# A change to a kernel

A Trainium2 kernel in raw Bass. Each change is traced through the code before it is run; then its result is given, and at the end why.

## The inputs

From the reference program:

~~~python
kernel_name = 'mk_gnn_preln_d4_gnn_r8_c2b613'
~~~

The reference program's inputs, by name, type and shape:

~~~text
x: float32 [1250, 512]
src: int32 [20000]
dst: int32 [20000]
edge_type_2: int32 [20000]
edge_weight: float32 [20000]
node_vec: float32 [1250]
L0_gnn_basis1: float32 [30, 512, 512]
L0_gnn_att1: float32 [2, 30]
L0_gnn_gate_w1: float32 [2, 512, 1]
L0_gnn_root1: float32 [512, 512]
L0_gnn_bias1: float32 [512]
L0_gnn_basis2: float32 [30, 512, 512]
L0_gnn_att2: float32 [2, 30]
L0_gnn_gate_w2: float32 [2, 512, 1]
L0_gnn_root2: float32 [512, 512]
L0_gnn_bias2: float32 [512]
L1_gnn_W0_1: float32 [512, 512]
L1_gnn_W1_1: float32 [512, 512]
L1_gnn_b1: float32 [512]
L1_gnn_W0_2: float32 [512, 512]
L1_gnn_W1_2: float32 [512, 512]
L1_gnn_b2: float32 [512]
L2_gnn_Ws_self: float32 [3, 512, 512]
L2_gnn_Ws_neigh: float32 [3, 512, 512]
L2_gnn_bs: float32 [3, 512]
L3_gnn_W: float32 [4, 512, 128]
L3_gnn_a: float32 [4, 256]
~~~

## The kernel

This version passes the check below. Parts that the changes do not touch are left out, as marked.

~~~python
from contextlib import ExitStack
import numpy as np
import concourse.bass as bass
from concourse import mybir
F32 = mybir.dt.float32
BF16 = mybir.dt.bfloat16
I32 = mybir.dt.int32
ALU = mybir.AluOpType
ACT = mybir.ActivationFunctionType
AX = mybir.AxisListType
NODES, H, EDGES, HEADS, LAT = 1250, 512, 20000, 4, 128
P = 125
NT = NODES // P
KT = H // 128
EC = EDGES // P
BUCKETS = NT * NT
CAP = 256
SLOTS = BUCKETS * CAP
CHUNKS = SLOTS // 128
BASES = 30
LN_EPS = 1e-5
NEG = -3.0e38
SLOPE = 0.2
RGCN0, RGCN1, CONV0, CONV1, SAGE0, SAGE1, SAGE2, GAT = range(8)
LAYERS = [RGCN0, RGCN1, CONV0, CONV1, SAGE0, SAGE1, SAGE2]
def is_rgcn(l):
    return l in (RGCN0, RGCN1)
def is_conv(l):
    return l in (CONV0, CONV1)
def is_sage(l):
    return l in (SAGE0, SAGE1, SAGE2)
def act_groups(l):
    return 3 if is_rgcn(l) else 1
def vec_groups(l):
    return 0 if l == GAT else 1
def build(nc, a, out):
    ctx = ExitStack()
    with ctx:
        def sb(name, shape, dt=F32):
            return ctx.enter_context(nc.sbuf_tensor(name, shape, dt))
        def sem(name):
            return ctx.enter_context(nc.semaphore(name))
        def scratch(name, shape, dt):
            return nc.dram_tensor(name, shape, dt, kind="Internal").ap()
# ... lines 45 to 56 left out
        selfs = big[:, 12500:].rearrange("p (t f) -> p t f", t=NT)
        running = big[0:P, 0:BUCKETS * EC].rearrange("p (b c) -> p b c", b=BUCKETS)
        zr = sb("zr", [128, 15360])
        parts = zr[:, :].bitcast(BF16).rearrange("p (r s k f) -> p r s k f", r=2, s=3, k=NT)
# ... lines 61 to 76 left out
        edges = sb("edges", [128, 2240])
# ... lines 78 to 95 left out
        iota_c = sb("iota_c", [128, 128], BF16)
        ones_bf = sb("ones_bf", [128, EC], BF16)
        att = sb("att", [128, 2, 2 * BASES])
        gate_w = sb("gate_w", [128, 2, KT, 2])
# ... lines 100 to 104 left out
        eps = sb("eps", [128, 1])
        fullest = sb("fullest", [128, 1])
        overflow = sb("overflow", [128, 1], I32)
        ps = ctx.enter_context(nc.psum_tensor("ps", [128, 8, 512], F32))
        const_ready = sem("const_ready")
# ... lines 110 to 117 left out
        scattered = sem("scattered")
        overflow_ready = sem("overflow_ready")
        raw_ready = sem("raw_ready")
        raw_step = sem("raw_step")
        chunk_hot = sem("chunk_hot")
        chunk_used = sem("chunk_used")
        row_stored = sem("row_stored")
# ... lines 125 to 189 left out
        def slab(n):
            return big[0:P, 6250 + 1250 * (n % 4):6250 + 1250 * (n % 4) + 1250]
# ... lines 192 to 205 left out
        before = rk[0:P, 1860:1960]
# ... lines 207 to 214 left out
        def overflowed(eng):
            eng.wait_ge(overflow_ready, 1)
            return eng.value_load(overflow[0:1, 0:1], min_val=0, max_val=1)
        def rest_tiles_before(l):
            return NT * sum(not is_conv(m) for m in range(l))
        def rest_before(l):
            n = NT * sum(2 if is_rgcn(m) else 1 if is_sage(m) else 0 for m in range(l))
            return n + (NT if l > SAGE0 else 0)
        def rows(ap2d, t):
            return ap2d[t * P:(t + 1) * P, :]
        def z_before(l, kind):
            return NT * sum(kind(m) for m in range(l))
        def agg_before(l):
            return NT * l
        def splits_before(l):
            return NT * sum(2 if is_rgcn(m) else 1 if is_sage(m) else 0 for m in range(l))
        def loads_before(l):
            return sum(4 if is_rgcn(m) or m == GAT else 3 for m in range(l))
        def wait_tiles(eng, n):
            if n <= NT * GAT:
                eng.wait_ge(zvec_mm, n)
            else:
                eng.wait_ge(zact_mm, z_before(GAT, act_groups) + n - NT * GAT)
        NBAS = 2 * BASES
        @block.sync
        def _(sp):
# ... lines 241 to 244 left out
            for n in range(NBAS):
# ... lines 246 to 248 left out
                sp.dma_start(basis_ring[:, n % 4],
                             a["L0_gnn_basis1"][b].rearrange("(k p) f -> p k f", p=128)[:, 2 * kh:2 * kh + 2, :]
                             ).then_inc(basis_in[n % 4], 16)
            sp.wait_ge(scattered, 16 * EC)
            general = overflowed(sp)
            with sp.If(general == 0):
                sp.dma_start(table, table_d.rearrange("(p j) f -> p j f", p=128)).then_inc(table_in, 16)
                for qd in range(NT):
                    sp.wait_ge(pair_act, 5 * (qd + 1))
                    sp.dma_start(weight_d[qd], stage_w[0:P, qd % 2].rearrange("p k c -> p (k c)")).then_inc(stage_out[qd % 2], 16)
                    sp.dma_start(count_d[:, qd, :], stage_c[0:P, qd % 2].rearrange("p k c -> p (k c)")).then_inc(stage_out[qd % 2], 16)
                for n in range(2):
                    sp.wait_ge(stage_out[n], 16 * NT)
            with sp.Else():
                for n, name in enumerate(("src", "dst", "edge_type_2")):
                    sp.dma_start(raw_in[:, n * EC:(n + 1) * EC].bitcast(I32), a[name].rearrange("(p c) -> p c", p=P)).then_inc(raw_ready, 16)
                sp.dma_start(raw_in[:, 3 * EC:], a["edge_weight"].rearrange("(p c) -> p c", p=P)).then_inc(raw_ready, 16)
                with sp.Fori(0, NT) as qd:
                    sp.wait_ge(pair_vec, 5 * qd + 6)
                    sp.dma_start(weight_d[bass.ds(qd, 1)].rearrange("o p n -> p (o n)"), stage_w[0:P, 0].rearrange("p k c -> p (k c)")).then_inc(row_stored, 16)
                    sp.dma_start(total_d[:, bass.ds(qd, 1), :].rearrange("p o n -> p (o n)"), stage_w[0:P, 1].rearrange("p k c -> p (k c)")).then_inc(row_stored, 16)
                    sp.dma_start(count_d[:, bass.ds(qd, 1), :].rearrange("p o n -> p (o n)"), stage_c[0:P, 0].rearrange("p k c -> p (k c)")).then_inc(row_stored, 16)
                    sp.dma_start(count_rest_d[:, bass.ds(qd, 1), :].rearrange("p o n -> p (o n)"), stage_c[0:P, 1].rearrange("p k c -> p (k c)")).then_inc(row_stored, 16)
                    for r in range(2):
                        sp.dma_start(typed_rest_d[:, r, bass.ds(qd, 1), :].rearrange("p o n -> p (o n)"), rest_row[:, r, :]).then_inc(row_stored, 16)
                sp.wait_ge(row_stored, 96 * NT)
            def load_rests(l, src):
                wait_tiles(sp, NT * (l + 1))
                rels = 2 if is_rgcn(l) else 1
                for n in range(NT * rels if l != SAGE0 else 2 * NT):
                    t, r = divmod(n % NT if l == SAGE0 else n, rels)
                    if rest_before(l) + n:
                        sp.wait_ge(rest_used, rest_before(l) + n)
                    sp.dma_start(rest_slab, src(r, t)).then_inc(rest_in, 16)
            def typed_rest(r, t):
                return typed_rest_d[:, r, :, t * P:(t + 1) * P]
            def count_rest(r, t):
                return count_rest_d[:, t, :].rearrange("p (k c) -> p k c", k=NT)
# ... lines 287 to 325 left out
            def load_head_rows(h):
                if h >= 2:
                    sp.wait_ge(expd, NT * (h - 1))
                for v in range(2):
                    sp.dma_start(head_rows[:, h % 2, v, :], rows_d[1, 4 * v + h].partition_broadcast(128)).then_inc(headrow_in[h % 2], 16)
# ... lines 331 to 346 left out
        def _(pool):
# ... lines 348 to 384 left out
            def load_x(q, src):
                if q >= 2:
                    pool.wait_ge(x_ready, q - 1)
                if q - 2 >= NT:
                    pool.wait_ge(x_stored[q % 2], 16 * ((q - 2) // 2 - NT // 2 + 1))
                pool.dma_start(xin[0:P, q % 2], src).then_inc(x_in[q % 2], 16)
# ... lines 391 to 396 left out
            pool.wait_ge(slots_ready, 1)
            for c in range(EC):
                pool.indirect_dma_start(table_d, bass.IndirectOffsetOnAxis(slot[:, c:c + 1], 0), rec[:, c, :], None,
                                        bounds_check=SLOTS - 1, oob_is_err=False).then_inc(scattered, 16)
            for l in LAYERS:
# ... lines 402 to 408 left out
                    def load(t):
                        load_x(NT * (blk + 1) + t, rows(a["x"] if blk == 0 else x_d[blk - 1], t))
                        if l == CONV1:
                            pool.dma_start(hin[0:P, t % 2], rows(hin_d, t)).then_inc(hin_in[t % 2], 16)
# ... lines 413 to 445 left out
        def _(pe):
            pe.wait_ge(const_ready, 6)
            def prefix_product():
                pe.wait_ge(totals_ready, 1)
                pe.matmul(ps[0:P, 4, 0:BUCKETS], lhsT=tri[0:P, 0:P], rhs=totals, start=True, stop=True)
                pe.matmul(ps[:, 4, 128:128 + BUCKETS], lhsT=ones_f[0:P, :], rhs=totals, start=True, stop=True).then_inc(prefix_ready, 1)
# ... lines 452 to 464 left out
            def transpose_tile(l, t):
                g = NT * l + t
                pe.wait_ge(h_ready, g + 1)
                if g >= 2:
                    pe.wait_ge(hT_ready, g - 1)
                for k in range(KT):
                    last = pe.transpose(ps[:, g % 2, k * P:(k + 1) * P], h_all[0:P, t, k * 128:(k + 1) * 128], ident[0:P, 0:P])
                last.then_inc(transposed, 1)
            def product(bank, l, t, w):
                g = NT * l + t
                for k in range(KT):
                    last = pe.matmul(bank, lhsT=hT[:, g % 2, k, :], rhs=w(k), start=(k == 0), stop=(k == KT - 1))
                return last
            def act_bank(q):
                if q >= 2:
                    pe.wait_ge(zact_out, q - 1)
                return ps[0:P, 2 + q % 2, :]
            def vec_bank(q):
                if q >= 2:
                    pe.wait_ge(zvec_out, q - 1)
                return ps[0:P, 4 + q % 2, :]
            def weight_products(l):
                pe.wait_ge(weights_in, 16 * loads_before(l + 1))
                if l == RGCN0:
                    pe.wait_ge(combined_out, 2)
                if l == RGCN1:
                    pe.wait_ge(w2_ready, 1)
                transpose_tile(l, 0)
                for t in range(NT):
                    if t + 1 < NT:
                        transpose_tile(l, t + 1)
                    pe.wait_ge(hT_ready, NT * l + t + 1)
                    qa = z_before(l, act_groups) + act_groups(l) * t
                    if is_rgcn(l):
                        product(act_bank(qa)[:, 0:2], l, t, lambda k: gate_w[:, l % 2, k, :]).then_inc(zact_mm, 1)
                        for r in range(2):
                            product(act_bank(qa + 1 + r), l, t, lambda k: wts[:, r, k, :]).then_inc(zact_mm, 1)
                    else:
                        last = product(act_bank(qa), l, t, lambda k: wts[:, 0, k, :])
                        last.then_inc(zact_mm, 1)
                    if l != GAT:
                        qv = z_before(l, vec_groups) + t
                        last = product(vec_bank(qv), l, t, lambda k: wts[:, 2, k, :])
                        last.then_inc(zvec_mm, 1)
            def aggregate(l):
                if is_rgcn(l) or is_sage(l):
                    pe.wait_ge(split_done, splits_before(l + 1))
                else:
                    pe.wait_ge(zact_out, z_before(l + 1, act_groups))
                if l == SAGE0:
                    pe.wait_ge(deg_out, 1)
                if not is_conv(l):
                    with pe.If(general != 0):
                        rels = 2 if is_rgcn(l) else 1
                        if l:
                            pe.wait_ge(agg_out, agg_before(l))
                        first = rest_before(l) + (NT if l == SAGE0 else 0)
                        for t in range(NT):
                            if rest_tiles_before(l) + t:
                                pe.wait_ge(rest_out, rest_tiles_before(l) + t)
                            for r in range(rels):
                                pe.wait_ge(rest_in, 16 * (first + t * rels + r + 1))
                                for k in range(NT):
                                    for s in range(3):
                                        last = pe.matmul(ps[0:P, 6, :], lhsT=rest_slab[:, k, :], rhs=parts[0:P, r, s, k, :],
                                                         start=(r == 0 and k == 0 and s == 0),
                                                         stop=(r == rels - 1 and k == NT - 1 and s == 2))
                                last.then_inc(rest_used, 1)
                        pe.wait_ge(rest_out, rest_tiles_before(l) + NT)
                for t in range(NT):
                    g = NT * l + t
                    if g >= 2:
                        pe.wait_ge(agg_out, g - 1)
                    bank = ps[0:P, 6 + g % 2, :]
                    if is_conv(l):
                        n = (l - CONV0) * NT + t
                        pe.wait_ge(slab_in[n % 4], 16 * (n // 4 + 1))
                        for k in range(NT):
                            last = pe.matmul(bank, lhsT=slab(n)[:, k * P:(k + 1) * P], rhs=zfull[0:P, k, :],
                                             start=(k == 0), stop=(k == NT - 1))
                    else:
                        rels = 2 if is_rgcn(l) else 1
                        for r in range(rels):
                            for k in range(NT):
                                lhsT = adj[0:P, r, k, t * P:(t + 1) * P] if is_rgcn(l) else adj[0:P, 0, t, k * P:(k + 1) * P]
                                for s in range(3):
                                    last = pe.matmul(bank, lhsT=lhsT, rhs=parts[0:P, r, s, k, :],
                                                     start=(r == 0 and k == 0 and s == 0),
                                                     stop=(r == rels - 1 and k == NT - 1 and s == 2))
                    last.then_inc(agg_mm, 1)
            weight_products(RGCN0)
            pe.wait_ge(zact_out, z_before(RGCN1, act_groups))
            pe.wait_ge(zvec_out, z_before(RGCN1, vec_groups))
            general = overflowed(pe)
            with pe.If(general == 0):
                for b in range(BUCKETS):
                    pe.wait_ge(hot_typed, b + 1)
                    if b >= 8 and b % 2 == 0:
                        pe.wait_ge(pair_act, b // 2 - 3)
                        pe.wait_ge(pair_vec, b // 2 - 3)
                    for v, (left, right) in enumerate((((1,), (0,)), ((5,), (0,)), ((0,), (1,)), ((0,), (2, 3, 4)))):
                        for j in range(2):
                            n = (2 * b + j) % 8
                            for i, rr in enumerate(right):
                                last = pe.matmul(ps[:, b % 8, v * P:(v + 1) * P], lhsT=onehots[:, n, left[0], :],
                                                 rhs=onehots[:, n, rr, 0:P], start=(j == 0 and i == 0),
                                                 stop=(j == 1 and i == len(right) - 1))
                    last.then_inc(hot_used, 1)
                pe.wait_ge(pair_act, BUCKETS // 2)
                pe.wait_ge(pair_vec, BUCKETS // 2)
            with pe.Else():
                with pe.Fori(0, NT) as qd:
                    with pe.Fori(0, NT // 2) as qp:
                        pe.wait_ge(pair_vec, 5 * qd + qp + 1)
                        for bb in range(2):
                            def chunk(c, first, last_one):
                                pe.wait_ge(chunk_hot, (10 * qd + 2 * qp + bb) * EC + c + 1)
                                for v, (left, right) in enumerate((((1, 0), (0,)), ((0, 5), (0,)), ((0, 0), (1,)), ((0, 0), (2, 3, 4)))):
                                    for rr in right:
                                        last = pe.matmul(ps[:, bb, v * P:(v + 1) * P], lhsT=onehots[0:P, left[0], left[1], :],
                                                         rhs=onehots[0:P, 0, rr, 0:P], start=first and v == 0,
                                                         stop=last_one, skip_group_check=True)
                                last.then_inc(chunk_used, 1)
                            chunk(0, True, False)
                            with pe.Fori(1, EC - 1) as c:
                                chunk(c, False, False)
                            chunk(EC - 1, False, True)
                pe.wait_ge(pair_vec, BUCKETS // 2 + 1)
            aggregate(RGCN0)
            for l in LAYERS[1:]:
                weight_products(l)
                if l == SAGE0:
                    pe.wait_ge(count_in, 16)
                    pe.wait_ge(agg_out, agg_before(SAGE0))
                    for t in range(NT):
                        for k in range(NT):
                            last = pe.matmul(ps[0:P, 6, t:t + 1], lhsT=adj[0:P, 0, t, k * P:(k + 1) * P], rhs=ones_bf[0:P, 0:1],
                                             start=(k == 0), stop=(k == NT - 1))
                    last.then_inc(deg_mm, 1)
                    with pe.If(general != 0):
                        for t in range(NT):
                            pe.wait_ge(rest_in, 16 * (rest_before(l) + t + 1))
                            for k in range(NT):
                                last = pe.matmul(ps[0:P, 7, t:t + 1], lhsT=rest_slab[:, k, :], rhs=ones_bf[0:P, 0:1],
                                                 start=(k == 0), stop=(k == NT - 1))
                            last.then_inc(rest_used, 1)
                aggregate(l)
            weight_products(GAT)
            for n in range(2):
                pe.wait_ge(score_ready, NT if n == 0 else NT + 1)
                if n == 0:
                    pe.wait_ge(agg_out, agg_before(GAT))
                pe.transpose(ps[0:8 * NT, 6, 0:P], (score if n == 0 else score2)[0:P].rearrange("p t v -> p (t v)"),
                             ident[0:P, 0:P]).then_inc(score_tr, 1)
            pe.wait_ge(zact_out, z_before(GAT + 1, act_groups))
            pe.wait_ge(score_row, 2)
            pe.wait_ge(gat_in, 2)
            for h in range(HEADS):
                for k in range(NT):
                    pe.wait_ge(attn, h * NT + k + 1)
                    if k == 0 and h >= 2:
                        pe.wait_ge(head_out, h - 1)
                    for t in range(NT):
                        last = pe.matmul(ps[0:P, 4 * (h % 2) + t // 3, (t % 3) * (LAT + 1):(t % 3 + 1) * (LAT + 1)],
                                         lhsT=attn_t[0:P, (h * NT + k) % 2, t * P:(t + 1) * P], rhs=hh[0:P, k, h, :],
                                         start=(k == 0 and t % 3 == 0), stop=(k == NT - 1), skip_group_check=True)
                    last.then_inc(attn_used, 1)
        @block.scalar
        def _(act):
            act.wait_ge(const_ready, 6)
            act.wait_ge(att_in, 32)
            def copy_half(kh):
                act.wait_ge(basis_used, BASES * (kh + 1))
                for r in range(2):
                    last = act.activation(wts[:, r, 2 * kh:2 * kh + 2, :], ps[:, 2 * r:2 * r + 2, :], ACT.Copy)
                last.then_inc(combined_out, 1)
            def std(q):
                act.wait_ge(var_ready, q + 1)
                act.activation(mv[0:P, 2:3], mv[0:P, 1:2], ACT.Sqrt, bias=eps[0:P, :]).then_inc(std_ready, 1)
            for n in range(NBAS):
                b = n % BASES
                if n >= 2:
                    act.wait_ge(basis_used, n - 1)
                if n == BASES:
                    copy_half(0)
                for r in range(2):
                    last = act.activation(diag[:, 2 * (n % 2) + r, :], ident[:, :], ACT.Copy,
                                          scale=att[:, 0, r * BASES + b:r * BASES + b + 1])
                last.then_inc(diag_ready, 1)
            copy_half(1)
            for t in range(NT):
                std(t)
            def copy_hT(l, t):
                g = NT * l + t
                act.wait_ge(transposed, g + 1)
                if g >= 2:
                    wait_tiles(act, g - 1)
                act.activation(hT[:, g % 2].rearrange("p k c -> p (k c)"), ps[:, g % 2, 0:KT * P], ACT.Copy).then_inc(hT_ready, 1)
            def empty_groups(l):
                s = splits_before(l)
                copy_hT(l, 0)
                for t in range(NT):
                    if t + 1 < NT:
                        copy_hT(l, t + 1)
                    q = z_before(l, act_groups) + act_groups(l) * t
                    if is_rgcn(l):
                        act.wait_ge(zact_mm, q + 1)
                        act.activation(gates[0:P, t % 2, :], ps[0:P, 2 + q % 2, 0:2], ACT.Sigmoid).then_inc(zact_out, 1)
                        act.wait_ge(zact_out, q + 1)
                        q += 1
                    for r in range(2 if is_rgcn(l) else 1):
                        act.wait_ge(zact_mm, q + 1)
                        bank = ps[0:P, 2 + q % 2, :]
                        if is_conv(l):
                            act.activation(zfull[0:P, t, :], bank, ACT.Copy).then_inc(zact_out, 1)
                        elif l == GAT:
                            act.activation(hh[0:P, t, :, 0:LAT], bank.rearrange("p (h f) -> p h f", h=HEADS), ACT.Copy).then_inc(zact_out, 1)
                        else:
                            scale = gates[0:P, t % 2, r:r + 1] if is_rgcn(l) else 1.0
                            if s >= 2:
                                act.wait_ge(split_done, s - 1)
                            act.activation(zt[0:P, s % 2], bank, ACT.Copy, scale=scale)
                            act.activation(parts[0:P, r, 0, t, :], bank, ACT.Copy, scale=scale).then_inc(zact_out, 1)
                            s += 1
                        q += 1
            empty_groups(RGCN0)
            def empty_pair(m):
                qd, qp = divmod(m, NT // 2)
                act.wait_ge(hot_used, 2 * m + 2)
                bank = 2 * m % 8
                def blk(v):
                    return ps[0:P, bank:bank + 2, v * P:(v + 1) * P]
                act.activation(adj[0:P, 1, qd, 2 * qp * P:2 * (qp + 1) * P].rearrange("p (n c) -> p n c", n=2), blk(1), ACT.Copy)
                if qp == 0 and qd >= 2:
                    act.wait_ge(stage_out[qd % 2], 32 * (qd // 2))
                act.activation(stage_c[0:P, qd % 2, 2 * qp:2 * qp + 2, :], blk(2), ACT.Copy)
                act.activation(stage_w[0:P, qd % 2, 2 * qp:2 * qp + 2, :], blk(3), ACT.Copy).then_inc(pair_act, 1)
            general = overflowed(act)
            with act.If(general == 0):
                for b in range(BUCKETS):
                    act.wait_ge(hot_ready, b + 1)
                    for j in (2 * b, 2 * b + 1):
                        last = act.activation(onehots[:, j % 8, 5, :], onehots[:, j % 8, 1, :], ACT.Copy, scale=table[:, j, 2:3])
                    last.then_inc(hot_typed, 1)
                    if b % 2 and b >= 3:
                        empty_pair((b - 3) // 2)
                empty_pair(BUCKETS // 2 - 1)
            for l in LAYERS[1:]:
                empty_groups(l)
                if l in (RGCN1, CONV1, SAGE2):
                    blk0 = NT * ((RGCN1, CONV1, SAGE2).index(l) + 1)
                    for t in range(NT):
                        std(blk0 + t)
            empty_groups(GAT)
            for n in range(2):
                act.wait_ge(score_tr, n + 1)
                if n:
                    act.wait_ge(rows_stored, 16 * NT)
                act.activation(score_rows, ps[0:8 * NT, 6, 0:P], ACT.Copy).then_inc(score_row, 1)
            def below_pos(i):
                h, k = divmod(i, NT)
                if k == 0:
                    act.wait_ge(headrow_in[h % 2], 32 * (h // 2 + 1))
                if i >= 2:
                    act.wait_ge(attn, i - 1)
                act.activation(pos_t[0:P, i % 2], head_rows[0:P, h % 2, 0, :], ACT.Relu, bias=minus_dst[0:P, k, h:h + 1]).then_inc(pos_ready, 1)
            act.wait_ge(score_ready, NT + 1)
            below_pos(0)
            for i in range(HEADS * NT):
                if i + 1 < HEADS * NT:
                    below_pos(i + 1)
                act.wait_ge(below, i + 1)
                act.activation(pos_t[0:P, i % 2], pos_t[0:P, i % 2], ACT.Exp, scale=-1.0).then_inc(expd, 1)
        @block.vector
        def _(dve):
            steps = [0]
            def step(ins):
                steps[0] += 1
                ins.then_inc(dve_step, 1)
                dve.wait_ge(dve_step, steps[0])
            dve.wait_ge(const_ready, 6)
            dve.wait_ge(edge_in, 64)
            sd, quo, low = rk[0:P, 640:960], rk[0:P, 960:1280], rk[0:P, 1280:1600]
            dve.tensor_copy(sd, rk[0:P, 0:320].bitcast(I32))
            step(dve.tensor_scalar(rec[:, :, 2], rk[0:P, 320:480].bitcast(I32), 0, None, ALU.not_equal))
            step(dve.tensor_scalar(quo, sd, float(P), None, ALU.is_ge))
            for k in range(2, NT):
                step(dve.scalar_tensor_tensor(quo, sd, float(k * P), quo, ALU.is_ge, ALU.add))
            step(dve.scalar_tensor_tensor(low, quo, -float(P), sd, ALU.mult, ALU.add))
            dve.tensor_copy(rec[:, :, 0], low[:, 0:EC])
            dve.tensor_copy(rec[:, :, 1], low[:, EC:2 * EC])
            dve.tensor_copy(rec[:, :, 3], rk[0:P, 480:640])
            step(dve.scalar_tensor_tensor(bucket, quo[:, EC:2 * EC], float(NT), quo[:, 0:EC], ALU.mult, ALU.add))
            for b in range(BUCKETS):
                last = dve.tensor_scalar(hot[:, b, :], bucket, float(b), 0.0, ALU.is_equal, ALU.add, accum_out=totals[:, b:b + 1])
            last.then_inc(totals_ready, 1)
            dve.wait_ge(prefix_ready, 1)
            dve.tensor_copy(before, ps[0:P, 4, 0:BUCKETS])
            step(dve.tensor_reduce(fullest[:, :], ps[:, 4, 128:128 + BUCKETS], AX.X, ALU.max))
            dve.tensor_scalar(overflow[:, :], fullest[:, :], CAP + 0.5, None, ALU.is_ge).then_inc(overflow_ready, 1)
            for b in range(BUCKETS):
                last = dve.tensor_tensor_scan(running[:, b, :], ones_bf[0:P, :], hot[:, b, :], before[:, b:b + 1], ALU.mult, ALU.add)
            step(last)
            step(dve.tensor_tensor(running, running, hot, ALU.mult))
            step(dve.tensor_reduce(rank, running.rearrange("p b c -> p c b"), AX.X, ALU.add))
            step(dve.tensor_scalar(high, rank, 128.5, -float(128 * CHUNKS - 1), ALU.is_ge, ALU.mult))
            step(dve.scalar_tensor_tensor(high, bucket, 2.0, high, ALU.mult, ALU.add))
            step(dve.tensor_scalar(rank, rank, -1.0, float(CHUNKS), ALU.add, ALU.mult))
            step(dve.tensor_tensor(rank, rank, high, ALU.add))
            dve.tensor_copy(slot, rank).then_inc(slots_ready, 1)
            def norm_relu(q, xt, ht):
                step(dve.bn_stats(stats[0:P, :], xt))
                dve.bn_aggr(mv[0:P, 0:2], stats[0:P, :]).then_inc(var_ready, 1)
                dve.wait_ge(std_ready, q + 1)
                step(dve.reciprocal(mv[0:P, 3:4], mv[0:P, 2:3]))
                step(dve.tensor_scalar(ht, xt, mv[0:P, 0:1], mv[0:P, 3:4], ALU.subtract, ALU.mult))
                dve.tensor_scalar(ht, ht, 0.0, None, ALU.max).then_inc(h_ready, 1)
            for t in range(NT):
                dve.wait_ge(x_in[t % 2], 16 * (t // 2 + 1))
                norm_relu(t, xin[0:P, t % 2], h_all[0:P, t])
                dve.engine_nop().then_inc(x_ready, 1)
            dve.wait_ge(node_in, 16)
            def self_terms_and_splits(l):
                s = splits_before(l)
                dve.wait_ge(weights_in, 16 * loads_before(l + 1))
                for t in range(NT):
                    q = z_before(l, act_groups) + act_groups(l) * t
                    for r in range(0 if is_conv(l) else 2 if is_rgcn(l) else 1):
                        dve.wait_ge(zact_out, q + (2 if is_rgcn(l) else 1) + r)
                        step(dve.tensor_tensor(zt[0:P, s % 2], zt[0:P, s % 2], parts[0:P, r, 0, t, :], ALU.subtract))
                        step(dve.tensor_copy(parts[0:P, r, 1, t, :], zt[0:P, s % 2]))
                        dve.tensor_tensor(parts[0:P, r, 2, t, :], zt[0:P, s % 2], parts[0:P, r, 1, t, :], ALU.subtract).then_inc(split_done, 1)
                        s += 1
                    qv = z_before(l, vec_groups) + t
                    dve.wait_ge(zvec_mm, qv + 1)
                    bank = ps[0:P, 4 + qv % 2, :]
                    if is_conv(l):
                        dve.scalar_tensor_tensor(selfs[0:P, t], bank, node_scale[0:P, t:t + 1], bias[0:P, l % 2, :],
                                                 ALU.mult, ALU.add).then_inc(zvec_out, 1)
                    else:
                        dve.tensor_tensor(selfs[0:P, t], bank, bias[0:P, l % 2, :], ALU.add).then_inc(zvec_out, 1)
            def epilogue(l, t):
                g = NT * l + t
                dve.wait_ge(agg_mm, g + 1)
                bank = ps[0:P, 6 + g % 2, :]
                tmp = ht_tmp[0:P, t % 2]
                if is_sage(l):
                    ins = dve.scalar_tensor_tensor(tmp, bank, inv_deg[0:P, t:t + 1], selfs[0:P, t], ALU.mult, ALU.add)
                else:
                    ins = dve.tensor_tensor(tmp, bank, selfs[0:P, t], ALU.add)
                ins.then_inc(agg_out, 1)
                dve.wait_ge(agg_out, g + 1)
                if l in (RGCN0, CONV0, SAGE0, SAGE1):
                    dve.tensor_scalar(h_all[0:P, t], tmp, 0.0, None, ALU.max).then_inc(h_ready, 1)
                    return
                q = NT * ((RGCN1, CONV1, SAGE2).index(l) + 1) + t
                x = xin[0:P, q % 2]
                dve.wait_ge(x_in[q % 2], 16 * (q // 2 + 1))
                if l == CONV1:
                    dve.wait_ge(hin_in[t % 2], 16 * (t // 2 + 1))
                    step(dve.scalar_tensor_tensor(tmp, tmp, 0.0, hin[0:P, t % 2], ALU.max, ALU.add))
                    step(dve.scalar_tensor_tensor(x, tmp, 0.5, x, ALU.mult, ALU.add))
                else:
                    step(dve.tensor_tensor(x, x, tmp, ALU.add))
                norm_relu(q, x, h_all[0:P, t])
                dve.engine_nop().then_inc(x_ready, 1)
            def add_rests(l):
                if is_conv(l):
                    return
                rels = 2 if is_rgcn(l) else 1
                first = rest_before(l) + (NT if l == SAGE0 else 0)
                with dve.If(general != 0):
                    for t in range(NT):
                        dve.wait_ge(rest_used, first + (t + 1) * rels)
                        if is_sage(l):
                            dve.scalar_tensor_tensor(selfs[0:P, t], ps[0:P, 6, :], inv_deg[0:P, t:t + 1], selfs[0:P, t], ALU.mult, ALU.add).then_inc(rest_out, 1)
                        else:
                            dve.tensor_tensor(selfs[0:P, t], ps[0:P, 6, :], selfs[0:P, t], ALU.add).then_inc(rest_out, 1)
                    dve.wait_ge(rest_out, rest_tiles_before(l) + NT)
            self_terms_and_splits(RGCN0)
            def all_edges():
                dve.wait_ge(raw_ready, 64)
                started = [0]
                def first(ins):
                    started[0] += 1
                    ins.then_inc(raw_step, 1)
                    dve.wait_ge(raw_step, started[0])
                wbf, wrest = ht_tmp[0:P, 0, 0:EC // 2].bitcast(BF16), ht_tmp[0:P, 1, 0:EC]
                w = raw_in[:, 3 * EC:]
                first(dve.tensor_copy(raw_node.rearrange("p v c -> p (v c)"), raw_in[:, 0:2 * EC].bitcast(I32)))
                first(dve.tensor_scalar(raw_type[:, 0, :], raw_in[:, 2 * EC:3 * EC].bitcast(I32), 0, None, ALU.is_equal))
                first(dve.tensor_scalar(raw_type[:, 1, :], raw_in[:, 2 * EC:3 * EC].bitcast(I32), 0, None, ALU.not_equal))
                first(dve.tensor_scalar(tile_base, iota_c[0:P, 0:NT], float(P), None, ALU.mult))
                first(dve.tensor_copy(wbf, w))
                first(dve.tensor_copy(raw_w[:, 0, :], wbf))
                first(dve.tensor_tensor(wrest, w, raw_w[:, 0, :], ALU.subtract))
                first(dve.tensor_copy(wbf, wrest))
                first(dve.tensor_copy(raw_w[:, 1, :], wbf))
                first(dve.tensor_tensor(raw_w[:, 2, :], wrest, raw_w[:, 1, :], ALU.subtract))
                per_pair = 4 + 3 * 2 + 1
                dve.engine_nop().then_inc(chunk_used, 1)
                dve.engine_nop().then_inc(pair_vec, 1)
                with dve.Fori(0, NT) as qd:
                    with dve.Fori(0, NT // 2) as qp:
                        done = [0]
                        def mark(ins):
                            done[0] += 1
                            ins.then_inc(raw_step, 1)
                        def wait_marks():
                            dve.wait_ge(raw_step, started[0] + (5 * qd + qp) * per_pair + done[0])
                        for bb in range(2):
                            mark(dve.tensor_scalar(rel_node[:, 0, :], raw_node[:, 0, :], tile_base[:, bass.ds(2 * qp + bb, 1)], None, ALU.subtract))
                            mark(dve.tensor_scalar(rel_node[:, 1, :], raw_node[:, 1, :], tile_base[:, bass.ds(qd, 1)], None, ALU.subtract))
                            with dve.Fori(0, EC) as c:
                                wait_marks()
                                dve.wait_ge(chunk_used, (10 * qd + 2 * qp + bb) * EC + c + 1)
                                src, dst = rel_node[:, 0, bass.ds(c, 1)], rel_node[:, 1, bass.ds(c, 1)]
                                dve.tensor_scalar(onehots[0:P, 0, 0, :], iota_c[0:P, :], src, None, ALU.is_equal)
                                dve.tensor_scalar(onehots[0:P, 0, 1, :], iota_c[0:P, :], dst, None, ALU.is_equal)
                                for s in range(3):
                                    dve.tensor_scalar(onehots[0:P, 0, 2 + s, :], iota_c[0:P, :], dst, raw_w[:, s, bass.ds(c, 1)], ALU.is_equal, ALU.mult)
                                dve.tensor_scalar(onehots[0:P, 0, 5, :], iota_c[0:P, :], dst, raw_type[:, 1, bass.ds(c, 1)], ALU.is_equal, ALU.mult)
                                dve.tensor_scalar(onehots[0:P, 1, 0, :], iota_c[0:P, :], dst, raw_type[:, 0, bass.ds(c, 1)], ALU.is_equal, ALU.mult).then_inc(chunk_hot, 1)
                        dve.wait_ge(chunk_used, (10 * qd + 2 * qp + 2) * EC + 1)
                        def blk(v):
                            return ps[0:P, 0:2, v * P:(v + 1) * P]
                        def cols(ap):
                            return ap[:, bass.ds(qp * (2 * P), 2 * P)].rearrange("p (n c) -> p n c", n=2)
                        total = cols(stage_w[0:P, 1].rearrange("p k c -> p (k c)"))
                        for v in range(3):
                            if v < 2:
                                near = cols(adj[0:P, v, bass.ds(qd, 1), :].rearrange("p o n -> p (o n)"))
                                rest = cols(rest_row[:, v, :])
                            else:
                                near = cols(stage_c[0:P, 0].rearrange("p k c -> p (k c)"))
                                rest = cols(stage_c[0:P, 1].rearrange("p k c -> p (k c)"))
                            mark(dve.tensor_copy(near, blk(v)))
                            wait_marks()
                            mark(dve.tensor_tensor(rest, blk(v), near, ALU.subtract))
                        mark(dve.tensor_copy(total, blk(0)))
                        wait_marks()
                        dve.tensor_tensor(total, total, blk(1), ALU.add)
                        dve.tensor_copy(cols(stage_w[0:P, 0].rearrange("p k c -> p (k c)")), blk(3)).then_inc(pair_vec, 1)
                    dve.wait_ge(row_stored, 96 * qd + 96)
            def untyped_pair(m):
                qd, qp = divmod(m, NT // 2)
                bank = 2 * m % 8
                dve.wait_ge(pair_act, m + 1)
                at = (slice(0, P), slice(None))
                cols = slice(2 * qp * P, 2 * (qp + 1) * P)
                dve.tensor_tensor(adj[0:P, 0, qd, cols].rearrange("p (n c) -> p n c", n=2), ps[0:P, bank:bank + 2, 0:P],
                                  adj[0:P, 1, qd, cols].rearrange("p (n c) -> p n c", n=2), ALU.subtract).then_inc(pair_vec, 1)
            general = overflowed(dve)
            steps_before = steps[0]
            with dve.If(general == 0):
                dve.wait_ge(table_in, 16)
                wbf, wrest = ht_tmp[:, 0, 0:CHUNKS // 2].bitcast(BF16), ht_tmp[:, 1, 0:CHUNKS]
                step(dve.tensor_copy(wbf, table[:, :, 3]))
                step(dve.tensor_copy(wpart[:, 0, :], wbf))
                step(dve.tensor_tensor(wrest, table[:, :, 3], wpart[:, 0, :], ALU.subtract))
                step(dve.tensor_copy(wbf, wrest))
                step(dve.tensor_copy(wpart[:, 1, :], wbf))
                step(dve.tensor_tensor(wpart[:, 2, :], wrest, wpart[:, 1, :], ALU.subtract))
                for b in range(BUCKETS):
                    if b >= 4:
                        dve.wait_ge(hot_used, b - 3)
                    for j in (2 * b, 2 * b + 1):
                        dve.tensor_scalar(onehots[:, j % 8, 0, :], iota_c[:, :], table[:, j, 0:1], None, ALU.is_equal)
                        dve.tensor_scalar(onehots[:, j % 8, 1, :], iota_c[:, :], table[:, j, 1:2], None, ALU.is_equal)
                        for s in range(3):
                            last = dve.tensor_scalar(onehots[:, j % 8, 2 + s, :], iota_c[:, :], table[:, j, 1:2], wpart[:, s, j:j + 1],
                                                     ALU.is_equal, ALU.mult)
                    last.then_inc(hot_ready, 1)
                    if b % 2 and b >= 3:
                        untyped_pair((b - 3) // 2)
                untyped_pair(BUCKETS // 2 - 1)
                for n in range(2):
                    dve.wait_ge(stage_out[n], 16 * NT)
            with dve.Else():
                dve.engine_nop().then_inc(dve_step, steps[0] - steps_before)
                all_edges()
            add_rests(RGCN0)
            wait_tiles(dve, NT)
            for t in range(NT):
                for n in range(6 * t, 6 * t + 6):
                    b, kh = divmod(n, 2)
                    dve.wait_ge(basis2_in[n % 2], 16 * (n // 2 + 1))
                    if n >= 2:
                        dve.wait_ge(basis2_used, n - 1)
                    for r in range(2):
                        w = wts[:, r, 2 * kh:2 * kh + 2, :]
                        coef = att[:, 1, r * BASES + b:r * BASES + b + 1]
                        if b == 0:
                            last = dve.tensor_scalar(w, basis2_ring[:, n % 2], coef, None, ALU.mult)
                        else:
                            last = dve.scalar_tensor_tensor(w, basis2_ring[:, n % 2], coef, w, ALU.mult, ALU.add)
                    last.then_inc(basis2_used, 1)
                epilogue(RGCN0, t)
            dve.wait_ge(basis2_used, 2 * BASES)
            dve.engine_nop().then_inc(w2_ready, 1)
            for l in LAYERS[1:]:
                self_terms_and_splits(l)
                if l == CONV0:
                    dve.wait_ge(hin_stored, 16 * NT)
                if l == SAGE0:
                    dve.wait_ge(deg_mm, 1)
                    step(dve.tensor_copy(inv_deg[0:P, :], ps[0:P, 6, 0:NT]))
                    with dve.If(general != 0):
                        dve.wait_ge(rest_used, rest_before(l) + NT)
                        dve.tensor_tensor(inv_deg[0:P, :], inv_deg[0:P, :], ps[0:P, 7, 0:NT], ALU.add).then_inc(rest_degree, 1)
                        dve.wait_ge(rest_degree, 1)
                    step(dve.tensor_scalar(inv_deg[0:P, :], inv_deg[0:P, :], 1.0, None, ALU.max))
                    dve.reciprocal(inv_deg[0:P, :], inv_deg[0:P, :]).then_inc(deg_out, 1)
                    dve.wait_ge(deg_out, 1)
# ... lines 979 to 1001 left out
            step(dve.scalar_tensor_tensor(top[0:P], top[0:P], SLOPE, top[0:P], ALU.mult, ALU.max))
            dve.tensor_scalar(minus_dst[0:P], score[0:P, :, 0:4], -1.0, None, ALU.mult)
            dve.tensor_scalar(minus_slope_dst[0:P], score[0:P, :, 0:4], -SLOPE, None, ALU.mult)
            dve.tensor_tensor(score2[0:P, :, 0:4], top[0:P], score[0:P, :, 4:8], ALU.subtract)
            dve.scalar_tensor_tensor(score2[0:P, :, 4:8], score[0:P, :, 4:8], -SLOPE, top[0:P], ALU.mult, ALU.add).then_inc(score_ready, 1)
            def finish_head(h):
                dve.wait_ge(attn_used, NT * (h + 1))
                b0 = 4 * (h % 2)
                den = ps[0:P, b0:b0 + 3, 0:3 * (LAT + 1)].rearrange("p n (c f) -> p n c f", c=3)[:, :, :, LAT]
                step(dve.tensor_scalar(rden[0:P, 0:9].rearrange("p (n c) -> p n c", n=3), den, 1e-30, None, ALU.max))
                step(dve.tensor_scalar(rden[0:P, 9:10], ps[0:P, b0 + 3, LAT:LAT + 1], 1e-30, None, ALU.max))
                step(dve.reciprocal(rden[0:P], rden[0:P]))
                for t in range(NT):
                    c0 = (t % 3) * (LAT + 1)
                    x = selfs[0:P, t, h * LAT:(h + 1) * LAT]
                    last = dve.scalar_tensor_tensor(x, ps[0:P, b0 + t // 3, c0:c0 + LAT], rden[0:P, t:t + 1], x, ALU.mult, ALU.add)
                last.then_inc(head_out, 1)
            dve.wait_ge(gat_typed, 1)
            dve.wait_ge(x3_in, 16)
            def smaller(i):
                dve.wait_ge(pos_ready, i + 1)
                dve.wait_ge(neg_ready, i + 1)
                dve.tensor_tensor(pos_t[0:P, i % 2], pos_t[0:P, i % 2], neg_t[0:P, i % 2], ALU.min).then_inc(below, 1)
# ... lines 1025 to 1038 left out
            with dve.If(general == 0):
                attention(lambda i: adj[0:P, 1, i % NT, :], lambda i: None)
            with dve.Else():
                steps[0] = steps_before
                attention(lambda i: total_row, lambda i: dve.wait_ge(total_in, 16 * (i + 1)))
_INS = ["x", "src", "dst", "edge_type_2", "edge_weight", "node_vec",
# ... lines 1045 to 1048 left out
def kernel(**inputs):
# ... lines 1050 to 1053 left out
    for name in _INS:
        arr = np.ascontiguousarray(inputs[name])
        arrays[f"in_{name}"] = arr
        args[name] = nc.dram_tensor(f"in_{name}", arr.shape, mybir.dt.from_np(arr.dtype), kind="ExternalInput").ap()
    out = nc.dram_tensor("out_x", (NODES, H), F32, kind="ExternalOutput").ap()
# ... lines 1059 to 1062 left out
~~~

## The check

Each version is built for the chip and then run in the instruction-level simulator with its race detector on. The run must end, and the outputs must be finite and agree with the reference within bounds. A version can fail by a data race, a semaphore race, a deadlock, NaN or inf, wrong values, a read of memory that it has not written, or a refusal by the build. The simulator fills memory that was never written with NaN and refuses most reads of bytes that still belong to an earlier tile.

## Change 1, to the kernel above

~~~diff
--- before.py
+++ after.py
@@ -761,7 +761,7 @@
             dve.wait_ge(prefix_ready, 1)
             dve.tensor_copy(before, ps[0:P, 4, 0:BUCKETS])
             step(dve.tensor_reduce(fullest[:, :], ps[:, 4, 128:128 + BUCKETS], AX.X, ALU.max))
-            dve.tensor_scalar(overflow[:, :], fullest[:, :], CAP + 0.5, None, ALU.is_ge).then_inc(overflow_ready, 1)
+            dve.tensor_scalar(overflow[:, :], fullest[:, :], 0.5, None, ALU.is_ge).then_inc(overflow_ready, 1)
             for b in range(BUCKETS):
                 last = dve.tensor_tensor_scan(running[:, b, :], ones_bf[0:P, :], hot[:, b, :], before[:, b:b + 1], ALU.mult, ALU.add)
             step(last)
~~~

### Trace

1. The diff has one hunk. The threshold of the `tensor_scalar` that writes `overflow` falls from `CAP + 0.5` = 256.5 to 0.5. Shape, dtype, engine and the `overflow_ready` increment are unchanged. Indirectly it selects the branch that every `overflowed(...)` reader takes.

2. What does `overflow` become? `fullest` is the maximum over 100 bucket totals, each a ones-matmul sum of 20000 edges, so the maximum is at least 200. 200 >= 0.5 gives 1 on all 128 partitions, legal for `max_val=1`. Sync, PE, ACT and DVE all leave `general == 0`; Sync, PE and DVE take the general branch and ACT, which has no `Else`, only skips its fast one, so they agree. The scatter into `table_d` is untouched: ranks and slots do not use `overflow`.

3. Can the chunk loop start? PE needs `chunk_hot >= 1`. DVE needs `pair_vec`-independent data and `chunk_used >= 1`, which `dve.engine_nop().then_inc(chunk_used, 1)` supplies. First trip: DVE writes the one-hots, chunk_hot=1; PE, past `pair_vec >= 1` from the second nop, consumes them, chunk_used=2; DVE c=1 waits for 2. Middle trip qd=3, qp=2, bb=1, c=7: base (30+4+1)*160=5600, and both sides wait for 5608. Last: 99*160+160=16000 for both, and DVE's evacuation wait is 100*160+1=16001, met by 16000 PE increments plus the nop. The single one-hot buffer is thereby handed over both ways.

4. Do DVE's own marks balance? `first` runs 10 times. Per pair: 2 marks for each bb (4), two for each v (6), one for total: 11 = `4 + 3 * 2 + 1`. At pair 0, bb=0 the wait is 12; bb=1 waits 14. At the last pair the total wait is 10+49*11+11=560, exactly the marks made. This closes the read-after-write of `rel_node`, `near` and `total`.

5. Does the PSUM accumulation survive four groups in one bank? `start=first and v == 0` clears the bank once; v=1..3 then overwrite on clear bits, and v=3 adds rr=3,4. The columns are disjoint, 500 of 512. The Trainium skill's PSUM page gives this as a working idiom. DVE reads banks 0 and 1 only after 16 chunks' worth of completions per its wait; that figure is wrong: it is 320 chunks per pair. PE's next pair waits for `pair_vec >= 5*qd+qp+1`, so no collision occurs.

6. Are values equivalent? v0 is type 0, v1 type 1, v2 counts, v3 three bf16 weight parts; `adj` gets 0 and 1 directly, where the fast path subtracts. Tile indices are dst=qd, src=2qp+bb, as `bucket` has it, provided the unseen rk load has the same src/dst order. Values 125..127 of `iota_c` reach only output rows above P, which are unread.

7. Row stores: six DMAs of 16 = 96. Sync waits for 5*qd+6 (6, then 51 at qd=9), DVE waits for 96*qd+96, final 960. The staging rows are drained before reuse. PE's closing `pair_vec >= 51` equals the nop plus 50.

8. Do the remainder passes balance? Firsts: RGCN0 0, RGCN1 20, SAGE0 degree 40 and aggregation 50, SAGE1 60, SAGE2 70. `load_rests` starts at 0, 20, 40 (20 loads), 60, 70, matching. Sync loads `rest_slab` only after `rest_used` reaches the previous number; PE waits for 16*(n+1). PE reuses bank 6 after `rest_out`, whose values run 0..10, 10..20, then from 20 at SAGE0, and leaves after the last, so the main aggregation cannot meet the DVE read.

9. Degree remainder: bank 7 is written after `agg_out >= 40`; DVE waits for rest_used=50 and then `rest_degree`. PE waits for `deg_out` before touching banks 6 and 7 again.

10. Skipped increments: `pair_act`, `hot_used`, `stage_out` stay 0, and printed waits on them lie inside fast branches. `dve_step` is made up by `steps[0] - steps_before` = 6, so later `step` waits hold. `wait_marks` uses its own semaphore.

11. The placement of `raw_in`, `onehots` and `rest_slab`, the body of `load_layer` and part of `attention` are left out; no fault is assumed there. About 96000 chunk matmuls lengthen the run; no printed line bounds it.

12. The change forces the fallback, which the counts show to be complete. The riskiest new access is DVE's evacuation of banks 0 and 1, closed by `dve.wait_ge(chunk_used, (10 * qd + 2 * qp + 2) * EC + 1)`. A pass is forecast, with residual risk in hidden aliasing and run length.

Verdict before the run: it passes the check (chance of passing: 82 in 100).

### Result

The version failed with a data race.

~~~text
RaceCondition: Single-core race (core 0)
WRITE(edges) without proper synchronization with prior op READ(edges) which is DVE instruction #1485, but this WRITE is only synchronized with DVE instructions through #1484.
Prior Instruction I-13655 : DVE TensorScalarPtr out=[dt.bfloat16@work_set:[[8192, 125], [1, 128]]] in=[dt.bfloat16@iota_c_set:[[128, 125], [1, 128]], dt.float32@edges_set:R[DVE_tmp_13660][[2240, 125], [1, 1]]] op0=AluOpType.is_equal reverse0=False op1=AluOpType.bypass reverse1=False apply_transpose=False is_tensor_scalar_addr=False is_scalar_tensor_tensor=False is_tensor_tensor_scan=False negate_second_output=False 
Current Instruction I-13706 : DVE TensorScalarPtr out=[dt.float32@edges_set+1760:[[2240, 125], [1, 160]]] in=[dt.float32@edges_set+640:[[2240, 125], [1, 160]], dt.float32@edges_set:R[DVE_tmp_13711][[2240, 125], [1, 1]]] op0=AluOpType.subtract reverse0=False op1=AluOpType.bypass reverse1=False apply_transpose=False is_tensor_scalar_addr=False is_scalar_tensor_tensor=False is_tensor_tensor_scan=False negate_second_output=False  update:S[raw_step]++1
~~~

## Trying a fix

The current instruction subtracts a `tile_base` column into `edges` at 1760: the rewrite of `rel_node[:, 0, :]` for `bb` = 1. The prior one, #1485, reads a register-held column of `edges` for a one-hot, likely `src` in trip c=159 of `bb` = 0. That trip waits for `chunk_used` 160 at the first pair, which counts the nop and PE's chunks 0 to 158, so DVE is known done only through chunk 158, #1484. Nothing between the last one-hots and the rewrite waits for them; `wait_marks` counts no one-hots. Line 1 of the change selects this branch. The repair must wait for all earlier chunks before either `rel_node` write. At the top of the `bb` body, `chunk_used` does this; between pairs the evacuation wait already does.

~~~diff
--- before.py
+++ after.py
@@ -874,4 +874,5 @@
                             dve.wait_ge(raw_step, started[0] + (5 * qd + qp) * per_pair + done[0])
                         for bb in range(2):
+                            dve.wait_ge(chunk_used, (10 * qd + 2 * qp + bb) * EC + 1)
                             mark(dve.tensor_scalar(rel_node[:, 0, :], raw_node[:, 0, :], tile_base[:, bass.ds(2 * qp + bb, 1)], None, ALU.subtract))
                             mark(dve.tensor_scalar(rel_node[:, 1, :], raw_node[:, 1, :], tile_base[:, bass.ds(qd, 1)], None, ALU.subtract))
~~~

At `bb` = 1 of the first pair the wait asks for 161: the nop plus 160 PE chunks, the last ordered after the final `chunk_hot` increment. That covers every one-hot read of both `rel_node` rows. At `bb` = 0 the count is already reached, 1 at the start and the evacuation count later, so no deadlock arises and no increment is added. The remaining risk is a second fault later in the fallback, in the remainder passes or the left-out attention code. Chance of passing: 80 in 100.

The patched version passed the check.

The pass confirms that the missing order lay between the last one-hots of one `bb` and the next `rel_node` writes, and that the fallback holds no second fault the check finds; the patched version was not run on a chip. That offset 1760 is row 0 rests on a layout in left-out lines. The patch cures the fault for the check. It also waits for PE's last chunk, which does not read `rel_node`; by the counts a wait for `chunk_hot` at `(10 * qd + 2 * qp + bb) * EC` would cover the same readers, but that version was not run.

## Why change 1 failed

The deciding rule is the check's: queue order on DVE does not by itself order a later write behind an earlier read; a wait or an explicit drain must cover the reader. Before the change `general` was evidently 0, so these lines did not run. The Trainium skill's VectorE page measures a same-engine read-after-write hazard, which one intervening DVE op removes. Here the order is a write after a read, with six one-hot writes between the `src` read and the rewrite.

On a chip. Only the checker objects to this; by the code and the pages no harm to the result on a chip follows (not run).

The trace in hindsight. Step 4 is where the fault was missed, by what it left out. It checked correctly that the marks balance and concluded "This closes the read-after-write of `rel_node`, `near` and `total`", but never asked what orders the opposite direction. Step 3 showed that the one-hot buffer is handed over both ways; that handover says nothing of the reads of `rel_node` in the last trip. The printed code shows the gap: the rewrite is the next `mark(...)` call after `with dve.Fori(0, EC) as c:`, and `wait_marks()` comes only after it.

Step 12 therefore named the wrong riskiest access and wrongly called the fallback "complete". Step 5 itself corrected its "16 chunks" to 320. The counts 5600, 5608, 16001, 560, 960 and 51 hold when recounted, and the pass of the patched version agrees with them.

To carry over. When a change makes a dormant branch run, check each buffer rewritten between inner loops for a same-engine write after read: find a wait or an explicit drain that covers the last trip's readers, since a handshake with another engine taken before that trip's reads covers only the trips before it.
